# A change to a kernel

A Trainium2 kernel in Tile for eight cores. Each change is traced through the code before it is run; then its result is given, and at the end why.

## The inputs

From the reference program:

~~~python
kernel_name = 'mk_macaron_d1_jaxref_r8_f08bbd'
~~~

The reference program's inputs, by name, type and shape, before any split over the cores:

~~~text
L0_attn_x: bfloat16 [16, 256, 256]
L0_attn_Wq: bfloat16 [2048, 256]
L0_attn_Wk: bfloat16 [512, 256]
L0_attn_Wv: bfloat16 [512, 256]
L0_attn_Wo: bfloat16 [256, 2048]
L0_attn_qn_w: bfloat16 [128]
L0_attn_kn_w: bfloat16 [128]
L0_ffn_gate_w: bfloat16 [256, 768]
L0_ffn_up_w: bfloat16 [256, 768]
L0_ffn_down_w: bfloat16 [768, 256]
L0_ffn_gate_scale: bfloat16 [768]
L0_ffn_up_scale: bfloat16 [768]
L0_ffn_down_scale: bfloat16 [256]
~~~

## The kernel

This version passes the check below.

~~~python
import numpy as np
import ml_dtypes
import concourse.bass as bass
import concourse.tile as tile
from concourse import mybir
BF = mybir.dt.bfloat16
F32 = mybir.dt.float32
ALU = mybir.AluOpType
ACT = mybir.ActivationFunctionType
PSUM = bass.MemoryType.PSUM
D = 256
T = 256
HD = 128
NH = 16
NKV = 4
I = 768
NIT = I // 128
LN_EPS = 1e-5
RMS_EPS = 1e-6
def input_shard_spec():
    r = ("core_a", "core_b", "hbm")
    return {
        "L0_attn_x": (r, None, None),
        "L0_attn_Wq": (r, None),
        "L0_attn_Wk": (("core_a", "core_b"), "hbm"),
        "L0_attn_Wv": (("core_a", "core_b"), "hbm"),
        "L0_attn_Wo": (None, r),
        "L0_ffn_gate_w": (None, r),
        "L0_ffn_up_w": (None, r),
        "L0_ffn_down_w": (None, r),
        "L0_ffn_down_scale": (r,),
    }
def _tables():
    inv = 1.0 / 10000.0 ** (np.arange(0, HD, 2, dtype=np.float32) / HD)
    fr = np.arange(T, dtype=np.float32)[:, None] * inv[None, :]
    emb = np.concatenate([fr, fr], axis=-1)
    sgn = np.where(np.arange(HD) < 64, -1.0, 1.0).astype(np.float32)
    cs = np.stack([np.cos(emb).T, sgn[:, None] * np.sin(emb).T], axis=1)
    ident = np.eye(HD, dtype=np.float32)
    p = np.arange(128)[:, None]
    q = np.arange(64)[None, :]
    m = ((p >= q) & (p <= q + 64)).astype(np.float32)
    m0 = (p <= q).astype(np.float32)
    mask = np.stack([m0, m, m, m], axis=1)
    neg = np.ascontiguousarray((mask.transpose(2, 1, 0) - 1.0) * 1e30)
    b = ml_dtypes.bfloat16
    return (cs.astype(np.float32), ident.astype(b), mask.astype(b), neg.astype(b))
def kernel(tc, ins, outs):
    nc = tc.nc
    V, S, G, PE, SP = nc.vector, nc.scalar, nc.gpsimd, nc.tensor, nc.sync
    x, Wq, Wk, Wv, Wo = (ins["L0_attn_" + n] for n in ("x", "Wq", "Wk", "Wv", "Wo"))
    out = outs[0]
    csn, cmn, mkn, ngn = _tables()
    cs_d = nc.inline_tensor(csn, name="cs_tab")
    cm_d = nc.inline_tensor(cmn, name="cm_tab")
    mk_d = nc.inline_tensor(mkn, name="mk_tab")
    ng_d = nc.inline_tensor(ngn, name="ng_tab")
    from contextlib import ExitStack
    es = ExitStack()
    with es:
        cp = es.enter_context(tc.tile_pool(name="const", bufs=1))
        wp = es.enter_context(tc.tile_pool(name="wts", bufs=1))
        tp = es.enter_context(tc.tile_pool(name="tmp", bufs=2))
        pp = es.enter_context(tc.tile_pool(name="ps", bufs=5, space=PSUM))
        ET = mybir.EngineType
        es.enter_context(tc.manual_schedule(engines={ET.PE, ET.Activation, ET.DVE, ET.Pool, ET.SP}))
        def mm_bank(shape, dt=F32):
            return pp.tile(shape, dt, name="mm")
        xt = cp.tile([128, 4, D], BF, name="xt")
        xsrc = x.rearrange("b (t p) d -> b p t d", p=128)
        cm = cp.tile([128, 128], BF, name="cm")
        ident = cm[:]
        IC, DC = I // 8, D // 8
        fw = wp.tile([128, 2, 2, IC], BF, name="fw")
        dw = wp.tile([128, NIT, DC], BF, name="dw")
        wn = wp.tile([128, 6, 128], BF, name="wn")
        won = wp.tile([128, 2, D], BF, name="won")
        dsb = cp.tile([128, DC], BF, name="dsb")
        SP.dma_start(out=xt[:, 0:2], in_=xsrc[0])
        S.dma_start(out=fw[:, 0], in_=ins["L0_ffn_gate_w"].rearrange("(k p) i -> p k i", p=128))
        SP.dma_start(out=fw[:, 1], in_=ins["L0_ffn_up_w"].rearrange("(k p) i -> p k i", p=128))
        S.dma_start(out=cm[:], in_=cm_d[:])
        with nc.allow_non_contiguous_dma(reason="small"):
            SP.dma_start(out=dw[:], in_=ins["L0_ffn_down_w"].rearrange("(p t) d -> p t d", p=128))
        S.dma_start(out=wn[:, 0:4].rearrange("p (t k) d -> p t (k d)", t=2), in_=Wq.rearrange("(t p) d -> p t d", p=128))
        SP.dma_start(out=wn[:, 4], in_=Wk[:, :])
        S.dma_start(out=wn[:, 5], in_=Wv[:, :])
        SP.dma_start(out=xt[:, 2:4], in_=xsrc[1])
        S.dma_start(out=won[:], in_=Wo.rearrange("(t p) d -> p t d", p=128))
        SP.dma_start(out=dsb[:], in_=ins["L0_ffn_down_scale"][:].partition_broadcast(128))
        mhalf = cp.tile([128, 4], F32, name="mhalf")
        G.memset(mhalf[:], -0.5)
        warm = cp.tile([128, 4, 128], BF, name="warm")
        G.memset(warm[:], 0.0)
        sml = cp.tile([128, 15], BF, name="sml")
        cs = cp.tile([128, 2, T], F32, name="cs")
        mask = cp.tile([128, 4, 64], BF, name="mask")
        knw = ins["L0_attn_kn_w"].rearrange("(p o) -> p o", o=1)
        with nc.allow_non_contiguous_dma(reason="small"):
            G.dma_start(out=sml[:, 0:6], in_=ins["L0_ffn_gate_scale"].rearrange("(p t) -> p t", p=128))
            G.dma_start(out=sml[:, 6:12], in_=ins["L0_ffn_up_scale"].rearrange("(p t) -> p t", p=128))
            G.dma_start(out=sml[:, 12:13], in_=ins["L0_attn_qn_w"].rearrange("(p o) -> p o", o=1))
            G.dma_start(out=sml[:, 13:14], in_=knw)
            SP.dma_start(out=sml[0:64, 14:15], in_=knw[64:128])
            SP.dma_start(out=sml[64:128, 14:15], in_=knw[0:64])
        SP.dma_start(out=cs[:], in_=cs_d[:])
        SP.dma_start(out=mask[:], in_=mk_d[:])
        eps_rms = cp.tile([128, 1], F32, name="eps_rms")
        V.memset(eps_rms[:], RMS_EPS)
        ones = cp.tile([128, 32], BF, name="ones")
        V.memset(ones[:], 1.0)
        def copy(eng, dst, src):
            if eng is S:
                S.copy(dst, src)
            else:
                eng.tensor_copy(out=dst, in_=src)
        class LN:
            def __init__(self, src, tts, dstT, off):
                self.src, self.tts, self.dstT, self.off = src, tts, dstT, off
                n = len(tts)
                self.mv = tp.tile([128, n, 2], F32, name="mv", bufs=8)
                self.ve = tp.tile([128, n], F32, name="ve", bufs=8)
                self.rs = tp.tile([128, n], F32, name="rs", bufs=8)
            def stats(self, j):
                st = tp.tile([128, 6], F32, name="st", bufs=4)
                V.bn_stats(out=st[:], in_=self.src[:, self.tts[j]])
                V.bn_aggr(out=self.mv[:, j], in_=st[:])
            def rstd(self):
                V.tensor_scalar(out=self.ve[:], in0=self.mv[:, :, 1], scalar1=LN_EPS, scalar2=None, op0=ALU.add)
                G.tensor_tensor(out=self.rs[:], in0=self.ve[:], in1=mhalf[:, 0:len(self.tts)], op=ALU.pow)
            def norm(self, again=False):
                if not again:
                    self.xn = [tp.tile([128, D], BF, name="xn", bufs=6) for _ in self.tts]
                for tt, j, xn in zip(self.tts, range(2), self.xn):
                    V.tensor_scalar(out=xn[:], in0=self.src[:, tt], scalar1=self.mv[:, j, 0:1], scalar2=self.rs[:, j:j + 1], op0=ALU.subtract, op1=ALU.mult)
            def transpose(self, eng):
                self.transpose_mm()
                self.transpose_copy(eng)
            def transpose_mm(self):
                n = len(self.tts)
                self.ps = ps = mm_bank([128, 2, n, 128], BF)
                for j in range(n):
                    for k in range(2):
                        PE.transpose(ps[:, k, j], self.xn[j][:, k * 128:(k + 1) * 128], ident)
            def transpose_copy(self, eng):
                n = len(self.tts)
                copy(eng, self.dstT[:, :, self.off:self.off + 128 * n].rearrange("p k (j t) -> p k j t", j=n), self.ps[:])
        U16 = mybir.dt.uint16
        def quant(dst, src, n):
            e = tp.tile([128, n], BF, name="qe", bufs=2)
            V.tensor_scalar(out=e[:].bitcast(U16), in0=src.bitcast(U16), scalar1=0x7F80, scalar2=None, op0=ALU.bitwise_and)
            c = tp.tile([128, n], BF, name="qc", bufs=2)
            V.tensor_scalar(out=c[:], in0=e[:], scalar1=2.0 ** -6, scalar2=24.0, op0=ALU.max, op1=ALU.mult)
            t = tp.tile([128, n], BF, name="qt", bufs=2)
            V.tensor_tensor(out=t[:], in0=src, in1=c[:], op=ALU.add)
            if len(dst.shape) == 4:
                t, c = (a[:].rearrange("p (x c t) -> p x c t", x=4, t=NIT) for a in (t, c))
            else:
                t, c = t[:], c[:]
            V.tensor_tensor(out=dst, in0=t, in1=c, op=ALU.subtract)
        W_N = (4 * IC, NIT * DC, 6 * 128, 2 * D)
        wmine = [wp.tile([128, n], BF, name="wmine%d" % i) for i, n in enumerate(W_N)]
        wall = [wp.tile([128, 8, n], BF, name="wall%d" % i) for i, n in enumerate(W_N)]
        def gate_up_w(i, it, k):
            x = (2 * i + k) * NIT + it
            return wall[0][:].rearrange("p r n -> p (r n)")[:, x::4 * NIT]
        def down_w(it):
            return wall[1][:, :, it * DC:(it + 1) * DC]
        def wq_T(h, k):
            return wall[2][:, h // 2, h % 2 * 256 + k * 128:h % 2 * 256 + k * 128 + 128]
        def wk_T(h, k):
            return wall[2][:, 2 * h + k, 512:640]
        def wv_T(k):
            return wall[2][:, k::2, 640:768]
        def wo_T(h):
            return wall[3][:, h // 2, h % 2 * D:h % 2 * D + D]
        def gather_w(i):
            ccw.remote_dma_broadcast_einops(wall[i][:], wmine[i][:], remote_sem=ccw.sems[i], repeat="R p f -> S p R f")
            ccw.wait_inc(ccw.sems[i], 16, acquire=[wall[i][:]])
        def prepare_gate_up():
            quant(wmine[0][:].rearrange("p (c x t) -> p x c t", x=4, t=NIT), fw[:].rearrange("p i k c -> p (i k c)"), 4 * IC)
            gather_w(0)
        def prepare_down():
            n = NIT * DC
            q = tp.tile([128, n], BF, name="dq", bufs=1)
            quant(q[:], dw[:].rearrange("p t d -> p (t d)"), n)
            V.tensor_scalar(out=dsb[:], in0=dsb[:], scalar1=0.5, scalar2=None, op0=ALU.mult)
            V.tensor_tensor(out=wmine[1][:].rearrange("p (t d) -> p t d", d=DC), in0=q[:].rearrange("p (t d) -> p t d", d=DC),
                            in1=dsb[:].unsqueeze(1).to_broadcast([128, NIT, DC]), op=ALU.mult)
            gather_w(1)
        def prepare_qkv(eng):
            ps = mm_bank([128, 6, 128], BF)
            for t in range(6):
                PE.transpose(ps[:, t], wn[:, t], ident)
            copy(eng, wmine[2][:], ps[:].rearrange("p t o -> p (t o)"))
            gather_w(2)
        def prepare_o(eng):
            ps = mm_bank([128, 2, 2, 128], BF)
            for h in range(2):
                for t in range(2):
                    PE.transpose(ps[:, h, t], won[:, t, h * 128:(h + 1) * 128], ident)
            copy(eng, wmine[3][:], ps[:].rearrange("p h t o -> p (h t o)"))
            gather_w(3)
        class FFN:
            def __init__(self, srcT, res, dst):
                self.srcT, self.res, self.dst = srcT, res, dst
                self.fT = tp.tile([128, NIT, T], BF, name="fT")
                self.po = [None, None]
            def gate_up(self, it, j=None):
                n, lo = (T, 0) if j is None else (128, 128 * j)
                ps = mm_bank([128, 2, n])
                for i in range(2):
                    for k in range(2):
                        PE.matmul(ps[:, i], gate_up_w(i, it, k), self.srcT[:, k, lo:lo + n], start=k == 0, stop=k == 1)
                sg = tp.tile([128, n], BF, name="sg%d" % n, bufs=5)
                S.activation(out=sg[:], in_=ps[:, 0], func=ACT.Silu, scale=gs[:, it:it + 1])
                V.scalar_tensor_tensor(out=self.fT[:, it, lo:lo + n], in0=ps[:, 1], scalar=us[:, it:it + 1], in1=sg[:], op0=ALU.mult, op1=ALU.mult)
            def down(self, j):
                self.down_mm(j)
                self.down_add(j)
            def down_mm(self, j):
                self.po[j] = po = pp.tile([128, D], F32, name="o", bufs=3)
                for it in range(NIT):
                    PE.matmul(po[:].rearrange("p (a c) -> p a c", a=8), self.fT[:, it, j * 128:(j + 1) * 128], down_w(it), start=it == 0, stop=it == NIT - 1)
            def down_add(self, j):
                V.tensor_tensor(out=self.dst[j], in0=self.po[j][:], in1=self.res[:, j], op=ALU.add)
        xnT1 = cp.tile([128, 2, 512], BF, name="xnT1")
        l0 = LN(xt, (0, 1), xnT1, 0)
        l1 = LN(xt, (2, 3), xnT1, 256)
        S.preload_act_table_set("silu_and_others")
        smf = cp.tile([128, 12], F32, name="smf")
        gs = smf[:, 0:6]
        us = smf[:, 6:12]
        x1 = cp.tile([128, 4, D], F32, name="x1")
        x2 = cp.tile([128, 4, D], F32, name="x2")
        f0 = FFN(xnT1[:, :, 0:256], xt[:, 0:2], [x1[:, j] for j in (0, 1)])
        f1 = FFN(xnT1[:, :, 256:512], xt[:, 2:4], [x1[:, j] for j in (2, 3)])
        xTs, khs, vts, cTs = [], [], [], []
        KEY0 = (0, 0, 64, 128)
        VT = (0, 0, 1, 2)
        for b in range(2):
            khs.append(cp.tile([128, 2, 4, T], BF, name="kh%d" % b))
            xTs.append(cp.tile([128, 2, T], BF, name="xT%d" % b))
            vts.append(cp.tile([128, 3, 512], BF, name="vt%d" % b))
            cTs.append(cp.tile([128, NH, T], BF, name="cT%d" % b))
        w1 = cp.tile([128, 3], F32, name="w1")
        tabs = cp.tile([128, 2, 2, T], BF, name="tabs")
        l2 = [LN(x1, (2 * b, 2 * b + 1), xTs[b], 0) for b in range(2)]
        def rope_tables():
            V.tensor_scalar(out=w1[:, 0:1], in0=sml[:, 12:13], scalar1=1.0, scalar2=None, op0=ALU.add)
            V.tensor_scalar(out=w1[:, 1:3], in0=sml[:, 13:15], scalar1=1.0, scalar2=HD ** -0.5, op0=ALU.add, op1=ALU.mult)
            G.tensor_scalar(out=tabs[:, 1, 0], in0=cs[:, 0], scalar1=w1[:, 1:2], scalar2=None, op0=ALU.mult)
            G.tensor_scalar(out=tabs[:, 1, 1], in0=cs[:, 1], scalar1=w1[:, 2:3], scalar2=None, op0=ALU.mult)
            G.tensor_scalar(out=tabs[:, 0, 0], in0=cs[:, 0], scalar1=w1[:, 0:1], scalar2=None, op0=ALU.mult)
            G.tensor_scalar(out=tabs[:, 0, 1], in0=cs[:, 1], scalar1=w1[:, 0:1], scalar2=-1.0, op0=ALU.mult, op1=ALU.mult)
        dp = es.enter_context(tc.tile_pool(name="dram", bufs=12, space=bass.MemoryType.DRAM))
        def to_dram(r, n):
            d = dp.tile([4, n], BF, name="rd")
            SP.dma_start(out=d[:], in_=r[0:128:32])
            return d
        def from_dram(dst, d):
            SP.dma_start(out=dst, in_=d[:].rearrange("h t -> (h t)").partition_broadcast(128))
        FAST_B = (0, 1)
        FAST_E = (9,)
        sel = cp.tile([128, 4, 128], BF, name="sel")
        G.memset(sel[:], 0.0)
        for h in range(4):
            G.memset(sel[32 * h:32 * h + 32, h], 1.0 / 32)
        def pe_broadcast(r, n):
            out = []
            for h2 in range(2):
                ps = mm_bank([128, 2, n])
                for hh in range(2):
                    PE.matmul(ps[:, hh], sel[:, 2 * h2 + hh], r[:], start=True, stop=True)
                out.append(ps)
            return out
        esum = cp.tile([128, 8, 2], F32, name="esum")
        rsum = cp.tile([128, 8], F32, name="rsum")
        tiny = cp.tile([128, 1], F32, name="tiny")
        G.memset(tiny[:], 2.0 ** -62)
        flag = cp.tile([1, 1], mybir.dt.int32, name="flag")
        class Bundle:
            def __init__(self, b, g):
                self.b, self.g = b, g
                self.i = 5 * b + (0 if g is None else g + 1)
                self.w = wk_T if g is None else lambda h, k: wq_T(4 * g + h, k)
                self.fast_b = self.i in FAST_B
            def A(self, engs=(S, S)):
                xT = xTs[self.b]
                if self.g is None:
                    self.k2 = wp.tile([128, 2, 4, T], BF, name="k2%d" % self.b, tag="rx%d" % (2 + self.b))
                    qb = self.k2[:, 0]
                else:
                    qb = tp.tile([128, 4, T], BF, name="qb", bufs=6)[:]
                self.qb = qb
                for h2 in range(2):
                    ps = mm_bank([128, 2, T])
                    for hh in range(2):
                        for k in range(2):
                            PE.matmul(ps[:, hh], self.w(2 * h2 + hh, k), xT[:, k, 0:T], start=k == 0, stop=k == 1)
                    copy(engs[h2], qb[:, 2 * h2:2 * h2 + 2], ps[:])
            def square(self, engs=(V, V)):
                self.sq = sq = tp.tile([128, 4, T], BF, name="sq", bufs=4)
                for h2 in range(2):
                    h = slice(2 * h2, 2 * h2 + 2)
                    engs[h2].tensor_tensor(out=sq[:, h], in0=self.qb[:, h], in1=self.qb[:, h], op=ALU.mult)
            def B(self):
                ss = pp.tile([128, T], F32, name="o", bufs=3)
                for h in range(4):
                    PE.matmul(ss[32 * h:32 * h + 32], ones[:], self.sq[:, h], start=True, stop=True, tile_position=(0, 32 * h))
                ln = tp.tile([128, T], F32, name="ln", bufs=2)
                self.r = r = tp.tile([128, T], BF, name="r", bufs=8)
                S.activation(out=ln[:], in_=ss[:], func=ACT.Ln, scale=1.0 / HD, bias=eps_rms[:])
                S.activation(out=r[:], in_=ln[:], func=ACT.Exp, scale=-0.5)
                if not self.fast_b:
                    self.rd = to_dram(r, T)
            def H(self):
                if self.fast_b:
                    self.rb = pe_broadcast(self.r, T)
                else:
                    self.rb = tp.tile([128, 4, T], BF, name="rb", bufs=5)
                    from_dram(self.rb[:].rearrange("p h t -> p (h t)"), self.rd)
            def swap_raw(self):
                for a, b in ((0, 64), (64, 0)):
                    SP.dma_start(out=self.k2[a:a + 64, 1], in_=self.k2[b:b + 64, 0])
            def CK(self):
                m = tp.tile([128, 2, 4, T], BF, name="m", bufs=4)
                V.tensor_tensor(out=m[:], in0=self.k2[:], in1=tabs[:, 1].unsqueeze(2).to_broadcast([128, 2, 4, T]), op=ALU.mult)
                V.tensor_tensor(out=m[:, 0], in0=m[:, 0], in1=m[:, 1], op=ALU.add)
                for h2 in range(2) if self.fast_b else (slice(0, 4),):
                    h = slice(2 * h2, 2 * h2 + 2) if self.fast_b else h2
                    V.tensor_tensor(out=khs[self.b][:, 0, h], in0=m[:, 0, h], in1=self.rb[h2][:] if self.fast_b else self.rb[:], op=ALU.mult)
            def C(self):
                if self.g is None:
                    return self.CK()
                qb = self.qb
                if self.fast_b:
                    for h2 in range(2):
                        V.tensor_tensor(out=qb[:, 2 * h2:2 * h2 + 2], in0=qb[:, 2 * h2:2 * h2 + 2], in1=self.rb[h2][:], op=ALU.mult)
                else:
                    V.tensor_tensor(out=qb, in0=qb, in1=self.rb[:], op=ALU.mult)
                self.m = m = tp.tile([128, 2, 4, T], BF, name="m", bufs=4)
                V.tensor_tensor(out=m[:], in0=qb.unsqueeze(1).to_broadcast([128, 2, 4, T]),
                                in1=tabs[:, 0].unsqueeze(2).to_broadcast([128, 2, 4, T]), op=ALU.mult)
            def K(self):
                kh = khs[self.b]
                for a, b in ((0, 64), (64, 0)):
                    SP.dma_start(out=kh[a:a + 64, 1], in_=kh[b:b + 64, 0])
            def D(self):
                g, mq, kh = self.g, self.m, khs[self.b]
                self.pt = pt = tp.tile([128, 4, 4, 64], BF, name="pt", bufs=6)
                for j2 in range(2):
                    ps = mm_bank([128, 2, 4, 64])
                    for jj in range(2):
                        j = 2 * j2 + jj
                        for i in range(2):
                            PE.matmul(ps[:, jj], kh[:, i, g, KEY0[j]:KEY0[j] + 128], mq[:, i, :, 64 * j:64 * j + 64], start=i == 0, stop=i == 1)
                    S.activation(out=pt[:, 2 * j2:2 * j2 + 2], in_=ps[:], func=ACT.Exp,
                                 accum_out=esum[:, 4 * self.b + g, j2:j2 + 1])
            def M(self, engs):
                for j2 in range(2):
                    p = self.pt[:, 2 * j2:2 * j2 + 2]
                    engs[j2].tensor_tensor(out=p, in0=p, in1=mask[:, 2 * j2:2 * j2 + 2].unsqueeze(2).to_broadcast([128, 2, 4, 64]), op=ALU.mult)
            def E(self):
                pl = pp.tile([128, 256], F32, name="o", bufs=3)
                for j in range(4):
                    PE.matmul(pl[32 * j:32 * j + 32], ones[:], self.pt[:, j].rearrange("p h q -> p (h q)"), start=True, stop=True, tile_position=(0, 32 * j))
                ll = tp.tile([128, 256], F32, name="ln", bufs=2)
                S.activation(out=ll[:], in_=pl[:], func=ACT.Ln, bias=tiny[:])
                self.rl = rl = tp.tile([128, 256], BF, name="r", bufs=8)
                k = 4 * self.b + self.g
                S.activation(out=rl[:], in_=ll[:], func=ACT.Exp, scale=-1.0, accum_out=rsum[:, k:k + 1])
                if self.i not in FAST_E:
                    self.rld = to_dram(rl, 256)
            def G(self):
                self.rlb = rlb = tp.tile([128, 4, 256], BF, name="rlb", bufs=5)
                if self.i in FAST_E:
                    for j2, ps in enumerate(pe_broadcast(self.rl, 256)):
                        copy(S, rlb[:, 2 * j2:2 * j2 + 2], ps[:])
                else:
                    from_dram(rlb[:].rearrange("p h t -> p (h t)"), self.rld)
            def F(self, j2):
                g = self.g
                ps = mm_bank([128, 2, 4, 64])
                for jj in range(2):
                    j = 2 * j2 + jj
                    PE.matmul(ps[:, jj], vts[self.b][:, VT[j], g * 128:(g + 1) * 128], self.pt[:, j], start=True, stop=True)
                V.tensor_tensor(out=cTs[self.b][:, 4 * g:4 * g + 4, 128 * j2:128 * j2 + 128].rearrange("p h (j q) -> p j h q", j=2),
                                in0=ps[:], in1=self.rlb[:, 2 * j2:2 * j2 + 2].rearrange("p j (h q) -> p j h q", h=4), op=ALU.mult)
        def check_sums(dst):
            V.tensor_scalar(out=esum[:], in0=esum[:], scalar1=2.0 ** 60, scalar2=None, op0=ALU.is_le)
            V.tensor_tensor(out=esum[:, :, 0], in0=esum[:, :, 0], in1=esum[:, :, 1], op=ALU.mult)
            V.scalar_tensor_tensor(out=dst, in0=rsum[:], scalar=2.0 ** 38, in1=esum[:, :, 0], op0=ALU.is_le, op1=ALU.mult)
        def raise_flag(ok):
            ps = pp.tile([32, 8, 8], F32, name="o", bufs=3)
            PE.matmul(ps[:], ones[:], ok, start=True, stop=True)
            cnt = tp.tile([1, 1], F32, name="cnt", bufs=1)
            V.tensor_reduce(out=cnt[:], in_=ps[0:1].rearrange("p a b -> p (a b)"), axis=mybir.AxisListType.X, op=ALU.min)
            V.tensor_scalar(out=flag[:], in0=cnt[:], scalar1=127.5, scalar2=None, op0=ALU.is_lt)
        def robust_attention(b):
            neg = tp.tile([64, 4, 128], BF, name="neg", bufs=1)
            SP.dma_start(out=neg[:], in_=ng_d[:])
            for g in range(4):
                u = Bundle(b, g)
                u.fast_b = True
                for st in "A square B H C".split():
                    getattr(u, st)()
                pt = tp.tile([128, 4, 4, 64], BF, name="pt", bufs=6)
                for h in range(4):
                    ps = mm_bank([64, 4, 128])
                    for j in range(4):
                        for i in range(2):
                            PE.matmul(ps[:, j], u.m[:, i, h, 64 * j:64 * j + 64], khs[b][:, i, g, KEY0[j]:KEY0[j] + 128], start=i == 0, stop=i == 1)
                    sm = tp.tile([64, 4, 128], F32, name="sm", bufs=2)
                    V.tensor_tensor(out=sm[:], in0=ps[:], in1=neg[:], op=ALU.add)
                    mx = tp.tile([64, 4], F32, name="mx")
                    V.tensor_reduce(out=mx[:], in_=sm[:], axis=mybir.AxisListType.X, op=ALU.max)
                    V.tensor_tensor(out=sm[:], in0=sm[:], in1=mx[:].unsqueeze(2).to_broadcast([64, 4, 128]), op=ALU.subtract)
                    S.activation(out=sm[:], in_=sm[:], func=ACT.Exp)
                    sl = tp.tile([64, 4], F32, name="sl")
                    V.tensor_reduce(out=sl[:], in_=sm[:], axis=mybir.AxisListType.X, op=ALU.add)
                    V.reciprocal(out=sl[:], in_=sl[:])
                    pb = tp.tile([64, 4, 128], BF, name="pb", bufs=2)
                    V.tensor_tensor(out=pb[:], in0=sm[:], in1=sl[:].unsqueeze(2).to_broadcast([64, 4, 128]), op=ALU.mult)
                    pT = mm_bank([128, 4, 64], BF)
                    for j in range(4):
                        PE.transpose(pT[:, j], pb[:, j], cm[0:64, 0:64])
                    S.copy(pt[:, :, h], pT[:])
                for j2 in range(2):
                    ps = mm_bank([128, 2, 4, 64])
                    for jj in range(2):
                        j = 2 * j2 + jj
                        PE.matmul(ps[:, jj], vts[b][:, VT[j], g * 128:(g + 1) * 128], pt[:, j], start=True, stop=True)
                    S.copy(cTs[b][:, 4 * g:4 * g + 4, 128 * j2:128 * j2 + 128].rearrange("p h (j q) -> p j h q", j=2), ps[:])
            for j in range(2):
                wo(b, j)
        def values(b, engs):
            for j in range(2):
                ps = mm_bank([128, 512])
                for k in range(2):
                    PE.matmul(ps[:].rearrange("p (a c) -> p a c", a=4), xTs[b][:, k, 128 * j:128 * j + 128], wv_T(k), start=k == 0, stop=k == 1)
                copy(engs[j], vts[b][:, 2 * j], ps[:])
        def values_mid(b):
            vt = vts[b]
            SP.dma_start(out=vt[0:64, 1], in_=vt[64:128, 0])
            SP.dma_start(out=vt[64:128, 1], in_=vt[0:64, 2])
        wops = {}
        def wo_mm(b, j, g):
            tt = 2 * b + j
            if g == 0:
                wops[tt] = pp.tile([128, D], F32, name="o", bufs=3)
            for h in range(4 * g, 4 * g + 4):
                PE.matmul(wops[tt][:], cTs[b][:, h, j * 128:(j + 1) * 128], wo_T(h), start=h == 0, stop=h == NH - 1)
        def wo_add(b, j):
            tt = 2 * b + j
            V.tensor_tensor(out=x2[:, tt], in0=wops[tt][:], in1=x1[:, tt], op=ALU.add)
        def wo(b, j):
            for g in range(4):
                wo_mm(b, j, g)
            wo_add(b, j)
        us_ = [Bundle(b, g) for b in range(2) for g in (None, 0, 1, 2, 3)]
        xnT3 = [cp.tile([128, 2, T], BF, name="xnT3%d" % b) for b in range(2)]
        l3 = [LN(x2, (tt,), xnT3[tt // 2], tt % 2 * 128) for tt in range(4)]
        NOK = (0, 0, 8, 0)
        xo = [cp.tile([128, D + NOK[i]], BF, name="xo%d" % i) for i in range(4)]
        g0 = FFN(xnT3[0], x2[:, 0:2], [xo[j][:, 0:D] for j in (0, 1)])
        g1 = FFN(xnT3[1], x2[:, 2:4], [xo[j][:, 0:D] for j in (2, 3)])
        osrc = out.rearrange("(r b) (t p) d -> b t p r d", b=2, p=128)
        def gather(cc, i):
            cc.remote_dma_broadcast_einops(every[i][:], xo[i][:], remote_sem=cc.sems[i], repeat="R p f -> S p R f")
        def store(cc, i):
            cc.wait_inc(cc.sems[i], 16, acquire=[every[i][:]])
            SP.dma_start(out=osrc[i // 2, i % 2], in_=every[i][:, :, 0:D])
        collective = lambda tiles: tc.collective(replica_groups=[list(range(8))], shared_outs=[e[:] for e in tiles], sems=4)
        def token(k, n, o):
            if k == "a":
                ln = (l0, l1)[n]
                ln.stats(0)
                ln.stats(1)
                ln.rstd()
            elif k == "b":
                (l0, l1)[n].norm()
            elif k == "c":
                (l0, l1)[n].transpose(o[0])
            elif k == "Q":
                (prepare_gate_up, prepare_down)[n]()
            elif k == "k":
                V.tensor_copy(out=smf[:], in_=sml[:, 0:12])
            elif k == "h":
                rope_tables()
            elif k in "pr":
                (f0, f1)["pr".index(k)].gate_up(n)
            elif k == "X":
                f0.down(n)
                l2[0].stats(n)
                if n:
                    l2[0].rstd()
            elif k == "L":
                l2[0].norm()
            elif k == "Y":
                l2[0].transpose(o[0])
            elif k == "z":
                S.preload_act_table_set("natural_log_exp_and_others")
            elif k == "u":
                us_[n].swap_raw()
            elif k == "v":
                values_mid(n)
            elif k == "A":
                us_[n].A(o)
            elif k == "S":
                us_[n].square(o)
            elif k == "K":
                us_[5 * n].K()
            elif k == "V":
                values(n, o)
            elif k == "M":
                us_[n].M(o)
            elif k in "BHCDEG":
                getattr(us_[n], k)()
            elif k in "Ff":
                us_[n].F("Ff".index(k))
            elif k == "w":
                prepare_qkv(o[0])
            elif k == "o":
                prepare_o(o[0])
            elif k == "#":
                PE.matmul(mm_bank([128, 512])[:], warm[:, 0], warm[:].rearrange("p h c -> p (h c)"), start=True, stop=True)
            elif k == "x":
                f1.down_mm(n)
            elif k == "y":
                f1.down_add(n)
                l2[1].stats(n)
                if n:
                    l2[1].rstd()
            elif k == "l":
                l2[1].norm()
            elif k == "t":
                l2[1].transpose(o[0])
            elif k == "W":
                tt, g = n // 4, n % 4
                wo_mm(tt // 2, tt % 2, g)
                if g == 3:
                    wo_add(tt // 2, tt % 2)
                    l3[tt].stats(0)
                    l3[tt].rstd()
            elif k == "N":
                l3[n].norm()
            elif k == "T":
                l3[n].transpose(o[0])
            elif k == "Z":
                S.preload_act_table_set("silu_and_others")
            elif k == "q":
                g0.gate_up(n)
            elif k == "g":
                g1.gate_up(n % 6, n // 6)
        order = """
            # # # # # # # # # # a0 Q0 b0 Q1 w0:S o0:S c0:S a1 k b1 p0 p1 p2 p3 p4 p5 c1:S r0 r1 X0 X1 h L r2 r3
            Y:V r4 r5 z x0 x1 A0:SS y0 A1:SS y1 A2:SS S0:VV B0 l S2:VV A4:VS S1:GG u0 t:V B2 A3:SS H0 B1 H2 S4:GV
            S3:GG B4 C0 A5:SV A6:SS H1 S5:GV C1 K0 B3 H4 S6:GG u5 V0:SS B5 C2 C4 A7:SS S7:GG B6 D1 M1:GG H3 A8:SS
            H5 B7 v0 H6 S8:VG C5 D2 M2:GG C3 H7 D4 M4:VG A9:SV B8 K1 S9:GG E1 V1:SS H8 E2 C6 D3 G1 B9 C7 M3:GG E4
            C8 G2 H9 D6 E3 F1 D7 G4 f1 M7:VV G3 D8 M6:GG F2 f2 E6 v1 M8:GG C9 E7 W0 W1 F4 F3 G6 W4 f4 E8 f3 D9 W2
            M9:GV W3 f6 F6 G7 W5 E9 W6 W7 F7 f7 G9 Z N1 W12 G8 W8 N0 f8 f9 W9 F8 W13 F9 T0:S T1:S W14 W15 q1 q5
            W10 W11 q3 q4 q2 q0 N2 N3 d1 T2:V T3:S d0 g1 g9 g0 g3 g10 g4 g5 g2 g7 g11 g8 g6 d2 d3
        """
        toks = [(t[0], t[1:].split(":")) for t in order.split()]
        toks = [(k, int(a[0] or 0), [{"S": S, "V": V, "G": G}[e] for e in (a[1] if len(a) > 1 else "")]) for k, a in toks]
        first = [k for k, _, _ in toks].index("d")
        prepared = 1 + max(i for i, (k, _, _) in enumerate(toks) if k in "Qwo")
        with collective(wall) as ccw:
            for t in toks[:prepared]:
                token(*t)
        for t in toks[prepared:first]:
            token(*t)
        every = [wp.tile([128, 8, D + NOK[i]], BF, name="every%d" % i, tag="rx%d" % i) for i in range(4)]
        with collective(every) as cc:
            last = None
            for k, n, o in toks[first:]:
                if k != "d":
                    token(k, n, o)
                    continue
                if n == 2:
                    check_sums(xo[2][:, D:D + 8])
                (g0 if n < 2 else g1).down(n % 2)
                gather(cc, n)
                if last is not None:
                    store(cc, last)
                last = n
            raise_flag(every[2][:, :, D:D + 8])
            store(cc, last)
        bad = nc.values_load(flag[0:1, 0:1], min_val=0, max_val=1)
        with tc.If(bad > 0, preferred_fallthrough_block=False):
            S.preload_act_table_set("natural_log_exp_and_others")
            for b in range(2):
                robust_attention(b)
                for ln in l3[2 * b:2 * b + 2]:
                    ln.stats(0)
                    ln.rstd()
                    ln.norm(True)
            S.preload_act_table_set("silu_and_others")
            for b, g in enumerate((g0, g1)):
                for ln in l3[2 * b:2 * b + 2]:
                    ln.transpose(V)
                for it in range(6):
                    g.gate_up(it)
                g.down(0)
                g.down(1)
            with collective(every) as cc:
                for i in range(4):
                    gather(cc, i)
                for i in range(4):
                    store(cc, i)
~~~

## The check

Each version is built for the chip and then run in the instruction-level simulator with its race detector on. The run must end, and the outputs must be finite and agree with the reference within bounds. A version can fail by a data race, a semaphore race, a deadlock, NaN or inf, wrong values, a read of memory that it has not written, or a refusal by the build. The simulator fills memory that was never written with NaN and refuses most reads of bytes that still belong to an earlier tile. Tile gives a tile its slot at its first write; tiles of one tag take their slots in the order in which the code first writes them, while other ready work may be reordered; a deadlock over slots is found when the kernel is built. The race detector takes semaphore waits and drains, with what follows from them, as order. Queue order serves between TensorE's matmuls and transposes, except in the row-tile case below; on another engine it does not order a compute instruction's write after an earlier compute instruction's read, whatever the distance. It also counts as data races, when nothing orders them, two engines on one PSUM bank and 32-partition quadrant, reads included; two matmuls from different row tiles of one tiling mode into one bank and quadrant; and two Pool instructions in which different Q7 cores both read or both write the same 16 partitions, the cores being counted from each operand's start partition. A wait on an engine's compute instruction covers its earlier compute instructions. Most reads of SBUF or PSUM bytes last written under another tensor's name are refused, padding included.

## Change 1, to the kernel above

~~~diff
--- before.py
+++ after.py
@@ -260,8 +260,8 @@
             return d
         def from_dram(dst, d):
             SP.dma_start(out=dst, in_=d[:].rearrange("h t -> (h t)").partition_broadcast(128))
-        FAST_B = (0, 1)
-        FAST_E = (9,)
+        FAST_B = (8,)
+        FAST_E = (6,)
         sel = cp.tile([128, 4, 128], BF, name="sel")
         G.memset(sel[:], 0.0)
         for h in range(4):
@@ -461,7 +461,8 @@
         us_ = [Bundle(b, g) for b in range(2) for g in (None, 0, 1, 2, 3)]
         xnT3 = [cp.tile([128, 2, T], BF, name="xnT3%d" % b) for b in range(2)]
         l3 = [LN(x2, (tt,), xnT3[tt // 2], tt % 2 * 128) for tt in range(4)]
-        NOK = (0, 0, 8, 0)
+        OKP = 3
+        NOK = [8 if i == OKP else 0 for i in range(4)]
         xo = [cp.tile([128, D + NOK[i]], BF, name="xo%d" % i) for i in range(4)]
         g0 = FFN(xnT3[0], x2[:, 0:2], [xo[j][:, 0:D] for j in (0, 1)])
         g1 = FFN(xnT3[1], x2[:, 2:4], [xo[j][:, 0:D] for j in (2, 3)])
@@ -554,13 +555,14 @@
             elif k == "g":
                 g1.gate_up(n % 6, n // 6)
         order = """
-            # # # # # # # # # # a0 Q0 b0 Q1 w0:S o0:S c0:S a1 k b1 p0 p1 p2 p3 p4 p5 c1:S r0 r1 X0 X1 h L r2 r3
-            Y:V r4 r5 z x0 x1 A0:SS y0 A1:SS y1 A2:SS S0:VV B0 l S2:VV A4:VS S1:GG u0 t:V B2 A3:SS H0 B1 H2 S4:GV
-            S3:GG B4 C0 A5:SV A6:SS H1 S5:GV C1 K0 B3 H4 S6:GG u5 V0:SS B5 C2 C4 A7:SS S7:GG B6 D1 M1:GG H3 A8:SS
-            H5 B7 v0 H6 S8:VG C5 D2 M2:GG C3 H7 D4 M4:VG A9:SV B8 K1 S9:GG E1 V1:SS H8 E2 C6 D3 G1 B9 C7 M3:GG E4
-            C8 G2 H9 D6 E3 F1 D7 G4 f1 M7:VV G3 D8 M6:GG F2 f2 E6 v1 M8:GG C9 E7 W0 W1 F4 F3 G6 W4 f4 E8 f3 D9 W2
-            M9:GV W3 f6 F6 G7 W5 E9 W6 W7 F7 f7 G9 Z N1 W12 G8 W8 N0 f8 f9 W9 F8 W13 F9 T0:S T1:S W14 W15 q1 q5
-            W10 W11 q3 q4 q2 q0 N2 N3 d1 T2:V T3:S d0 g1 g9 g0 g3 g10 g4 g5 g2 g7 g11 g8 g6 d2 d3
+            # a0 # Q0 # # a1 b0 b1 # Q1 w0:S o0:S k # # # c0:S c1:S # p5 p0 p4 p1 p2 p3 r3 r2 X0 X1 r1 r4 r0 r5 #
+            # x0 L z Y:S y0 x1 y1 A0:SS A2:SS A4:SS u0 h S0:VV S2:VV B0 l B2 S4:VV A1:VV t:V B4 S1:VG H0 A3:VS H2
+            S3:GV A5:SV B1 C0 H4 C2 A7:SS S5:GG H1 S7:GG C4 V0:SS K0 B3 # # B5 V1:SS C1 u5 A9:SS B7 # A6:SS H5 #
+            H3 S9:GG v0 S6:VG D2 A8:SS D4 # M2:VG C5 S8:GG H7 B9 M4:GG E2 K1 H9 # D1 # B8 B6 # G2 C3 C7 # D3
+            M1:VG H8 E4 H6 # M3:GG # E1 G4 # C8 D7 # C9 F2 E3 f2 D8 D9 C6 # M7:GG G1 G3 E7 M8:VG v1 G7 M9:GV f4
+            F1 F4 D6 M6:VG E8 E9 F3 f3 W0 W1 f1 G8 G9 E6 W2 W3 W4 G6 F7 f6 F6 N0 W5 f7 f8 W6 W7 T0:S W8 W12 f9
+            W13 F8 N1 W9 F9 W14 W15 T1:S W10 W11 Z q2 q1 q0 q5 q3 q4 N3 N2 # d1 T3:V T2:S d0 g1 g4 g7 g8 g10 g9
+            g5 g11 g2 g6 # g0 g3 d3 # d2 # # # # # # #
         """
         toks = [(t[0], t[1:].split(":")) for t in order.split()]
         toks = [(k, int(a[0] or 0), [{"S": S, "V": V, "G": G}[e] for e in (a[1] if len(a) > 1 else "")]) for k, a in toks]
@@ -578,14 +580,14 @@
                 if k != "d":
                     token(k, n, o)
                     continue
-                if n == 2:
-                    check_sums(xo[2][:, D:D + 8])
+                if n == OKP:
+                    check_sums(xo[OKP][:, D:D + 8])
                 (g0 if n < 2 else g1).down(n % 2)
                 gather(cc, n)
                 if last is not None:
                     store(cc, last)
                 last = n
-            raise_flag(every[2][:, :, D:D + 8])
+            raise_flag(every[OKP][:, :, D:D + 8])
             store(cc, last)
         bad = nc.values_load(flag[0:1, 0:1], min_val=0, max_val=1)
         with tc.If(bad > 0, preferred_fallthrough_block=False):
~~~

### Trace

1. The hunks, in order.
 - `FAST_B` goes from `(0, 1)` to `(8,)`, and `FAST_E` from `(9,)` to `(6,)`. This moves bundles between `pe_broadcast` (tag `mm`) and the DRAM route (tags `rd`, `rb`, `rlb`).
 - `OKP = 3`; `NOK` becomes `[0,0,0,8]`. This touches `xo[2]`, `xo[3]`, `every[2]`, `every[3]` and tags `rx2`, `rx3`.
 - `order` is rewritten: every engine's queue order, and the lifetimes on tags `mm`, `o`, `qb`, `sq`, `m`, `pt`, `rb`, `rlb`, `r`, `xn`.
 - `check_sums` runs at `n == OKP`; `raise_flag` reads `every[OKP]`.

2. `FAST_B`. Bundle 0 is now slow: B runs `to_dram(r, T)`, and H allocates `rb` [128,4,T] and runs `from_dram`. In `CK` the loop becomes `(slice(0, 4),)`, so `h = h2` and `khs[0][:, 0, 0:4]` is written from `m[:, 0, 0:4]` and `self.rb[:]`; shapes are [128,4,256] throughout. Bundle 8 is fast: H8 makes two `mm` tiles of [128,2,256] fp32, 2 KiB each, one bank apiece. C8 multiplies `qb` halves on VectorE with one PSUM and one SBUF input. The Trainium skill on PSUM allows at most one PSUM tensor input, so this is legal.

3. `FAST_E`. E6 keeps `rl`; G6 broadcasts it and ScalarE copies into `rlb`. E9 now goes through DRAM. DRAM tiles: nine B plus seven E, so 16 of tag `rd`. The ninth B is B6. E2 and G2 come around it, and each earlier `rd` is read at its H or G. At E7 only a few are unread.

4. `NOK`. `every[2]` is 8·256·2 = 4096 bytes, `every[3]` 8·264·2 = 4224. The `k2` tiles on rx2 and rx3 are 2·4·256·2 = 4096. The sum merely swaps between the two tags. `g1` writes `xo[j][:, 0:D]`, and `check_sums` writes `xo[3][:, 256:264]`, so the gather of `xo[3]` sends only written bytes. `osrc` takes `0:D`. Is `k21` still read when rx3 becomes `every[3]`? Its last readers are u5 and C5, both long before `d1`.

5. The tail: d1, d0, d3, d2. Trip 1 gathers 1. Trip 2 gathers 0 and stores 1. Trip 3 runs `check_sums`, down(1), gathers 3 and stores 0. Trip 4 gathers 2 and stores 3, whose `cc.wait_inc(cc.sems[3], 16, acquire=[every[3][:]])` precedes `raise_flag(every[3]...)`. Then `store(cc, 2)`. Each semaphore keeps one gather and one wait. Moving the flag to piece 3 needed d3 before d2, and the string has that.

6. Producers in the new `order`, first stretch. a0, a1 precede b0, b1; these precede c0, c1; Q0, Q1, w0, o0 keep their relative order, so gathers still use sems 0 to 3 in turn and `prepared` ends at o0. k is before p5. p0–p5 are all before X0; r0–r5 all before x0. x0, y0, x1, y1 alternate, then l, then t. A0, A2, A4 follow Y; A5 follows t. h comes before C0.

7. The bundles. For each i, A, S, B, H, C, D, M, E, G, F is checked. Bundle 0: A0 u0 S0 B0 H0 C0 K0, and K0 precedes D2, the first D. Bundle 5: A5 S5 B5 u5 H5 C5 K1, before D7. Bundle 8: A8 S8 B8 H8 C8 D8 M8 E8 G8 f8 F8. Bundle 6: A6 S6 B6 H6 C6 D6 M6 E6 G6 f6 F6. v0 precedes F2; v1 precedes F7. Bundle 3: H3 C3 D3 M3 E3 G3 F3. No stage precedes its producer.

8. Output projection. W0–W3 need F1, F2, F3, F4: W0 and W1 come after F3, and F4 precedes W2. W4 follows f1; W5 to W7 follow f2, f3, f4. W8 follows F6, W12 f6, W13 f7, W9 F7, W14 f8, W15 f9, W10 F8, W11 F9. N0 follows W3, N1 W7, N3 and N2 W15 and W11. T0 and T1 precede q2; q0–q5 precede d1. The g list is 1,4,7,8,10,9,5,11,2,6,0,3, which is all twelve before d3.

9. Could slots deadlock, a tile needing a slot that only a later token frees?
 - `qb`, 6: A2, A4, A1, A3, A7, A9 are six; the seventh, A6, follows C2, C4, C1.
 - `pt`, 6: D2, D4, D1, D3, D7 are five; F2 and f2 free one; D8, D9 make six; f4 and F4 precede D6.
 - `m`, 4: the peak is C2, C4, C1, three. D2, D4 then free two, so C5 fits.
 - `sq`, 4: the peak is three at S5, S7 with S3 waiting for B3.
 - `rb`, 5: at most three. `rlb`, 5: G1, G3, G7 with G4 make four; later G7, G8, G9, G6 make four.
 - `o`, 3: W8 and W12 hold two together, with no other `o` user until W15 and W11 release them; E6 sits beside one.
 - `mm`, 5: H8 holds two until C8, with only `#` matmuls between, leaving three.
 - `r`, 8: r8 waits from B8 to H8, rl6 from E6 to G6; few others are alive.
 - `xn`, 6: L and l follow the releases at c0 and c1; N0 to N3 are four kept for the branch.
 Since every remaining wait looks backward in code order, no cycle forms.

10. Operand legality by engine. PSUM copies are chosen only from S and V (A1:VV, A3:VS, A5:SV, Y:S, t:V, T3:V). GpSimd appears only in squares and masks, whose operands are SBUF. They span all 128 partitions from partition 0, so each Q7 core keeps its own sixteen.

11. Activation tables. All r tokens precede z, so Silu is done before the Ln/Exp set. The last Exp or Ln is E6, before Z; Silu resumes with q2. An ACTIVATE outside its set would give garbage by the Trainium skill on activation tables if no table load were placed before it, but none falls there.

12. New `#` tokens write a fresh `mm` tile from `warm`, which GpSimd zeroed at the start; nobody reads the result. The ones after d2 are ordinary PE work before `raise_flag`. No row tiles are involved, since K is 128.

13. The `If` branch forces `u.fast_b = True`, so `FAST_B` does not reach it; `gather` and `store` there send and wait by index for all four pieces, and `xo[3]`'s extra columns are already written.

14. Weighing: no missing producer, slot cycle, illegal operand or unpaired semaphore was found. The riskiest new access is `raise_flag`'s read of `every[3]`, closed by the wait in `store(cc, 3)` during trip d2; next is D6's `pt` slot, closed by f4 and F4. The forecast is that the version passes.

Verdict before the run: it passes the check (chance of passing: 90 in 100).

### Result

The version passed the check.

## Why change 1 passed

A near version failed with a data race:

~~~text
concourse.bass_interp.WorkerRaceCondition: Worker process crashed during simulation: 1 (exit code 1), 3 (exit code 1), 4 (exit code 1), 5 (exit code 1), 6 (exit code 1), 7 (exit code 1), 8 (exit code 1)
Worker 1 raised bass_rust.RaceCondition: Multi-core race on every2_1322: prior op issued by core 0, current op issued by core 0 (detected on core 0)
READ(every2_1322) without proper synchronization with prior op WRITE(every2_1322) that updates collective_6_88 to 2, but this READ only waited on collective_6_88 >= 0.
[cut]
~~~

From that version to this one:

~~~diff
--- before.py
+++ after.py
@@ -462,5 +462,6 @@
         xnT3 = [cp.tile([128, 2, T], BF, name="xnT3%d" % b) for b in range(2)]
         l3 = [LN(x2, (tt,), xnT3[tt // 2], tt % 2 * 128) for tt in range(4)]
-        NOK = (0, 0, 8, 0)
+        OKP = 3
+        NOK = [8 if i == OKP else 0 for i in range(4)]
         xo = [cp.tile([128, D + NOK[i]], BF, name="xo%d" % i) for i in range(4)]
         g0 = FFN(xnT3[0], x2[:, 0:2], [xo[j][:, 0:D] for j in (0, 1)])
@@ -580,6 +581,6 @@
                     token(k, n, o)
                     continue
-                if n == 2:
-                    check_sums(xo[2][:, D:D + 8])
+                if n == OKP:
+                    check_sums(xo[OKP][:, D:D + 8])
                 (g0 if n < 2 else g1).down(n % 2)
                 gather(cc, n)
@@ -587,5 +588,5 @@
                     store(cc, last)
                 last = n
-            raise_flag(every[2][:, :, D:D + 8])
+            raise_flag(every[OKP][:, :, D:D + 8])
             store(cc, last)
         bad = nc.values_load(flag[0:1, 0:1], min_val=0, max_val=1)
~~~

The risk lies in the tail. The new `order` has `d3 # d2` before its closing `#` tokens, where the old one ended `d2 d3`. In the loop each trip gathers its own piece, then stores the piece of the trip before through `if last is not None: store(cc, last)`. Pieces 1, 0 and 3 therefore have their `cc.wait_inc(cc.sems[i], 16, acquire=[every[i][:]])` inside the loop. Piece 2 gets its wait only in the final `store(cc, last)`, after `raise_flag`.

A settled rule decides the case: `wait_inc`, as called here, executes nothing, and of the accesses to the acquired buffers it makes only the later ones wait. `raise_flag(every[OKP][:, :, D:D + 8])` with `OKP = 3` reads a piece already acquired on trip d2, so its read waits for 16. `NOK`, `check_sums` and the read move together, so the eight columns exist and are written before `gather(cc, 3)`.

The near version keeps `every[2]` as the flag's piece under the same order. Its read comes before any wait on that piece. The message says so: a READ of `every2_1322` that "only waited on collective_6_88 >= 0", against a push that brings the count to 2. The full count is 16, from eight senders adding 2 each. The first kernel read `every[2]` safely, because its last trip, d3, stored piece 2.

On a chip. No chip run of this version is shown, and a pass in the simulator leaves that open.

The trace in hindsight. The forecast was right, and for the real reason. Step 5 decided it: trip 4 stores 3 before `raise_flag`, and "Moving the flag to piece 3 needed d3 before d2". The near version's race confirms that dependence on order.

Step 10 has one false phrase, "GpSimd appears only in squares and masks". `rstd` also runs `G.tensor_tensor` with `ALU.pow`, and `rope_tables` runs four `G.tensor_scalar` instructions. Their operands are in SBUF as well, so its conclusion stands. Step 3 is off too: at E7 none of the earlier `rd` tiles is unread.

The pass settles the slot question of step 9 for the build. It also settles the order of steps 6 to 8 for the simulated run; the fallback arm's behaviour when the flag is raised is not shown.

To carry over. When the order of a pipelined send/store loop changes, check that every read of a received buffer placed before the final store names a piece whose `wait_inc` with `acquire=` already stands earlier in code.
